# A change to a kernel

A Trainium2 kernel in raw Bass. Each change is traced through the code before it is run; then its result is given, and at the end why.

## The inputs

From the reference program:

~~~python
kernel_name = 'mk_adaln_attn_ffn_d1_seqx_r8_685fd6'
~~~

The reference program's inputs, by name, type and shape:

~~~text
x: float32 [128, 32, 256]
cond_2048: float32 [128, 256]
L0_cond_W_ih: float32 [256, 768]
L0_cond_W_hh: float32 [256, 768]
L0_cond_b_ih: float32 [768]
L0_cond_b_hh: float32 [768]
L0_attn_Wq: float32 [256, 256]
L0_attn_bq: float32 [256]
L0_attn_Wk: float32 [256, 256]
L0_attn_bk: float32 [256]
L0_attn_Wv: float32 [256, 256]
L0_attn_bv: float32 [256]
L0_attn_Wo: float32 [256, 256]
L0_attn_bo: float32 [256]
L0_cond2_coupling: float32 [256, 256]
L0_cond2_bias: float32 [256]
L0_ffn_w_gate: float32 [832, 256]
L0_ffn_w_up: float32 [832, 256]
L0_ffn_w_down: float32 [256, 832]
~~~

## The kernel

This version passes the check below. Parts that the changes do not touch are left out, as marked.

~~~python
import math
from contextlib import ExitStack
import concourse.bass as bass
from concourse import mybir
F32 = mybir.dt.float32
BF16 = mybir.dt.bfloat16
FP16 = mybir.dt.float16
F32R = mybir.dt.float32r
ALU = mybir.AluOpType
ACT = mybir.ActivationFunctionType
X = mybir.AxisListType.X
T = 32
B = 128
NI = 832
NK = 7
DT = 0.01
EPSILON = 0.08
ALPHA = 0.7
BETA = 0.8
CLAMP = 20.0
HALF = 1536.0
MAGIC = 12582912.0 + 0x6600
TINY = 1e-5
# ... lines 24 to 34 left out
def build(nc, xT, condT, wih, whh, bih, bhh, wq, wk, wv, wo, bqkvo, coupT, cbias, wgT, wuT, wdT, out):
    c = DT / 2
    K1 = EPSILON * c
    A = K1 * BETA
    SH = ALPHA / BETA
    n2 = 1 - A + A * A
    n3 = 1 - 2 * A * n2
    U = 3 / K1
# ... lines 43 to 46 left out
    horner = (decay / n3, n3 / (2 * n2), n2 / (1 - A), 2 * (1 - A))
# ... lines 48 to 50 left out
    with ExitStack() as ctx:
        def sb(name, shape, dt=F32):
            return ctx.enter_context(nc.sbuf_tensor(name, shape, dt))
        def sem(name):
            return ctx.enter_context(nc.semaphore(name))
        PS = ctx.enter_context(nc.psum_tensor("PS", [128, 8, 512], F32))
        x_s = sb("x_s", [128, 2, T * B])
        h_s = sb("h_s", [128, 2, T * B])
        q_s = sb("q_s", [128, 2, T * B])
        k_s = sb("k_s", [128, 2, T * B])
# ... lines 61 to 69 left out
        ident = sb("ident", [128, 128])
        identh = sb("identh", [128, 128], FP16)
        ones = sb("ones", [128, 128])
# ... lines 73 to 75 left out
        mag = sb("mag", [128, 2])
# ... lines 77 to 79 left out
        two = lambda a: a.rearrange("p (m n) -> p m n", m=2)
        raw = lambda a: a.bitcast(F32R)
        flat = lambda a: a.rearrange("p k n -> p (k n)")
        cm = lambda a, m: a[:, m * 128:(m + 1) * 128]
# ... lines 84 to 88 left out
        wg_q = halves(wrk[:, 0:832].bitcast(BF16))
        wu_q = halves(h_s[:, 0, 0:832].bitcast(BF16))
        wd_q = h_s[:, 0, 1344:2240].bitcast(BF16).rearrange("p (k n) -> p k n", k=NK)
# ... lines 92 to 103 left out
        PR, PN, PZ = PS[:, 0, 0:256], PS[:, 1, 0:256], PS[:, 2, 0:256]
# ... lines 105 to 109 left out
        PT = [big[:, 2048 + 2048 * r:4096 + 2048 * r].rearrange("p (u n) -> p u n", u=16) for r in range(2)]
# ... lines 111 to 130 left out
        id_q1, id_s2, id_z3 = (take(128) for _ in range(3))
        qn = [take(256) for _ in range(2)]
        pn = [take(256) for _ in range(2)]
        qs = [take(256) for _ in range(3)]
        th = take(256)
        w_ = take(256)
        u3, uz, v1, W3, WZ, dq, t1, t2, t3, t4 = (take(256) for _ in range(10))
        qf = take(256)
        ob = [take(256) for _ in range(2)]
        sg = take(NI)
        hN = [take(NI) for _ in range(2)]
        hf = take(NK * 128)
        sm_ = take(64)
        wvec = take(8)
        qiT = halves(take(128).bitcast(BF16))
        hqT = take(NK * 64).bitcast(BF16).rearrange("p (k n) -> p k n", k=NK)
        bfh = lambda bank, a, n: PS[:, bank, a:a + n // 2].bitcast(FP16)
        low = lambda a: a.bitcast(FP16).rearrange("p (n two) -> p n two", two=2)[:, :, 0]
        PQ, sqP = PS[:, 0:2, 0:128], PS[:, 4, 0:256]
        pg, po, ph = PS[:, 2:4, 0:416], PS[:, 5, 0:256], bfh(7, 0, NK * 128)
        pq, px, pqi = PS[:, 6, 0:256], PS[:, 5, 256:512], bfh(6, 256, 256)
        drive = k_s[:, 0, 1792:3840].rearrange("p (r k n) -> p r k n", r=2, k=2)
        I_at = lambda t: drive[:, t // 4 % 2, :, t % 4 * B:(t % 4 + 1) * B]
        x1n = [k_s[:, 1, 1792 + 256 * r:2048 + 256 * r] for r in range(2)]
        drive_done = lambda t: 2 * (t // 4) + 4 if t else 2
        by416 = lambda a: a.rearrange("p (s n) -> p s n", s=2)
        q_at = lambda i, a, n=1: sm_[:, 8 * (i % 4) + a:8 * (i % 4) + a + n]
        h_at = lambda i, a, n=1: sm_[:, 32 + 8 * (i % 4) + a:32 + 8 * (i % 4) + a + n]
        wide = lambda a, n: a.broadcast_to([128, n])
        pk = [min(128, NI - k * 128) for k in range(NK)]
# ... lines 161 to 172 left out
        s_ar, s_u, s_v, s_az, s_a, s_h = (sem(n) for n in ("s_ar", "s_u", "s_v", "s_az", "s_a", "s_h"))
# ... lines 174 to 180 left out
        s_mx, s_sm, s_sum, s_ri, s_P, s_PT, s_F, s_add = (
            sem(n) for n in ("s_mx", "s_sm", "s_sum", "s_ri", "s_P", "s_PT", "s_F", "s_add"))
        s_wz, s_abs, s_wsum, s_wmean, s_wrec, s_wrnd, s_wtop, s_wq, s_wd = (
            sem(n) for n in ("s_wz", "s_abs", "s_wsum", "s_wmean", "s_wrec", "s_wrnd", "s_wtop", "s_wq", "s_wd"))
        s_q0, s_cb, s_mag, s_cp = sem("s_q0"), sem("s_cb"), sem("s_mag"), sem("s_cp")
        s_x1t, s_x1k, s_dr = sem("s_x1t"), sem("s_x1k"), sem("s_dr")
        s_th, s_sq, s_w, s_ps, s_next, s_seed = (sem(n) for n in ("s_th", "s_sq", "s_w", "s_ps", "s_next", "s_seed"))
        s_t3, s_t4, s_p, s_q = (sem(n) for n in ("s_t3", "s_t4", "s_p", "s_q"))
        s_u3, s_uz, s_v1, s_W3, s_WZ, s_dq, s_t1, s_t2 = (
            sem(n) for n in ("s_u3", "s_uz", "s_v1", "s_W3", "s_WZ", "s_dq", "s_t1", "s_t2"))
        s_turnq, s_turnqi, s_gate, s_up, s_turnh, s_down = (
            sem(n) for n in ("s_turnq", "s_turnqi", "s_gate", "s_up", "s_turnh", "s_down"))
        s_red, s_tq, s_s1, s_hN, s_mxh, s_thh, s_s2, s_osc, s_out, s_wvec = (
            sem(n) for n in ("s_red", "s_tq", "s_s1", "s_hN", "s_mxh", "s_thh", "s_s2", "s_osc", "s_out", "s_wvec"))
        s_qf, s_qiT, s_sg, s_hf, s_hqT = (sem(n) for n in ("s_qf", "s_qiT", "s_sg", "s_hf", "s_hqT"))
        s_st = [sem("s_st0"), sem("s_st1")]
        first, at_step, last, number = bulk_units()
        numbered = {n: u for u, n in number.items()}
        def slot_free(e, u):
# ... lines 200 to 206 left out
        def sync(sp):
# ... lines 208 to 232 left out
            sp.dma_start(wo_s, kp(wo)).then_inc(ld_wo, 16)
            sp.wait_ge(s_Vp, 8)
            sp.dma_start(coup, kp(coupT)).then_inc(ld_coup, 16)
            for i, w in enumerate((wgT, wuT)):
                sp.dma_start(halves(w_src[i]), kp(w)).then_inc(ld_w[i], 16)
            wdv = stages[2].rearrange("p (k n) -> p k n", k=NK)
            sp.dma_start(wdv[:, 0:6], wdT[0:768, :].rearrange("(k p) n -> p k n", p=128)).then_inc(ld_wd, 16)
            sp.dma_start(wdv[0:64, 6], wdT[768:832, :]).then_inc(ld_wd, 16)
            for i in range(T):
                sp.wait_ge(s_out, i + 1)
                sp.dma_start(out[:, i, :], ob[i % 2]).then_inc(s_st[i % 2], 16)
            sp.wait_ge(s_st[0], 16 * 16)
            sp.wait_ge(s_st[1], 16 * 16)
        def tensor(pe):
            def bulk_unit(u):
# ... lines 248 to 272 left out
                for i, (y, x) in enumerate(passes):
                    r = pe.matmul(p, y, x, start=i == 0, stop=i == len(passes) - 1)
                r.then_inc(s_bulk, 1)
            pe.wait_ge(s_const, 1)
            for i in range(8):
                pe.matmul(PS[:, 0, 0:128], ones[:, :], ones[:, :], start=True, stop=True)
            pe.wait_ge(ld_x0[0], 32)
            for u in first:
                bulk_unit(u)
# ... lines 282 to 294 left out
                    r.then_inc(done, 1)
                for u in at_step[t]:
                    bulk_unit(u)
            pe.wait_ge(s_hi, T)
            for u in last:
                w, m = divmod(u[2], 2)
                ms = slice(m * 128, (m + 1) * 128)
# ... lines 302 to 395 left out
            def add(m, w, x):
                return pe.matmul(PS[:, m, 0:128], w, x, start=False, stop=True, skip_group_check=True)
            def coupled(slot, scale=None, x=None):
                pe.wait_ge(s_seed, 2 * slot + 1)
                pe.wait_ge(s_th, 2 * slot + 1)
                add(0, coupU[:, 0, 0:128], cm(th, 0))
                pe.wait_ge(s_seed, 2 * slot + 2)
                add(1, coupU[:, 0, 128:256], cm(th, 0))
                pe.wait_ge(s_th, 2 * slot + 2)
                for m in range(2):
                    r = add(m, coupU[:, 1, m * 128:(m + 1) * 128], cm(th, 1))
                    if x is not None:
                        r = add(m, scale, cm(x, m))
                    r.then_inc(s_ps, 1)
            pe.wait_ge(s_cp, 4)
            for t in range(T + 4):
                rk = t < T
                if 0 <= t - 1 < T:
                    i = t - 1
                    if i:
                        pe.wait_ge(s_qiT, i)
                    for k in range(2):
                        pe.wait_ge(s_q, 2 * i + k + 1)
                        r = pe.transpose(cm(pq, k), cm(qn[t % 2], k), ident[:, :])
                    r.then_inc(s_turnq, 1)
                if rk:
                    coupled(4 * t)
                if 0 <= t - 3 < T:
                    i = t - 3
                    if i:
                        pe.wait_ge(s_hqT, i)
                    pe.wait_ge(s_hf, i + 1)
                    for k in range(NK):
                        r = pe.transpose(ph[:, k * 128:(k + 1) * 128], low(hf[:, k * 128:(k + 1) * 128]), identh[:, :])
                    r.then_inc(s_turnh, 1)
                if rk:
                    coupled(4 * t + 1, id_q1, qn[t % 2])
                if 0 <= t - 1 < T:
                    pe.wait_ge(s_qf, t)
                    for k in range(2):
                        r = pe.transpose(cm(pqi, k), low(cm(qf, k)), identh[:, :])
                    r.then_inc(s_turnqi, 1)
                if 0 <= t - 3 < T:
                    i = t - 3
                    if i:
                        pe.wait_ge(s_osc, i)
                        pe.wait_ge(s_x1k, i)
                    else:
                        pe.wait_ge(s_wd, 1)
                    pe.wait_ge(s_hqT, i + 1)
                    for k in range(NK):
                        r = pe.matmul(po, hqT[0:pk[k], k, :], wd_q[0:pk[k], k, :], start=k == 0, stop=k == NK - 1)
                    r.then_inc(s_down, 1)
                if rk:
                    coupled(4 * t + 2, id_s2, qs[0])
                if 0 <= t - 1 < T:
                    i = t - 1
                    if i:
                        pe.wait_ge(s_hN, 2 * i)
                    else:
                        pe.wait_ge(s_wq, 1)
                    pe.wait_ge(s_qiT, i + 1)
                    for g in range(2):
                        for k in range(2):
                            r = pe.matmul(pg[:, g], qiT[:, k, :], wg_q[:, k, g * 416:(g + 1) * 416],
                                          start=k == 0, stop=k == 1)
                    r.then_inc(s_gate, 1)
                if 0 <= t - 2 < T:
                    i = t - 2
                    if i == 0:
                        pe.wait_ge(s_add, 16)
                    else:
                        pe.wait_ge(s_x1k, i)
                    if i >= 2:
                        pe.wait_ge(s_osc, i - 1)
                    for k in range(2):
                        r = pe.transpose(cm(px, k), x_s[:, k, i * B:(i + 1) * B], ident[:, :])
                    r.then_inc(s_x1t, 1)
                if rk:
                    coupled(4 * t + 3, id_z3, qs[1])
                if 0 <= t - 1 < T:
                    i = t - 1
                    if i == 0:
                        pe.wait_ge(s_wq, 2)
                    pe.wait_ge(s_sg, i + 1)
                    for g in range(2):
                        for k in range(2):
                            r = pe.matmul(pg[:, g], qiT[:, k, :], wu_q[:, k, g * 416:(g + 1) * 416],
                                          start=k == 0, stop=k == 1)
                    r.then_inc(s_up, 1)
        def scalar(ac):
            def gi_out(u):
                kind, n, m = u
                if n == 0 and m == 0:
                    ac.wait_ge(s_bg, 2)
                ac.wait_ge(s_bulk, number[u] + 1)
                ac.activation(gi[:, n % 2, m, :], bulk_bank(u), ACT.Identity, bias=bg[:, m:m + 1]).then_inc(s_gi, 1)
            ac.wait_ge(s_const, 1)
            ac.activation(wsum[:, 3:4], ones[:, 0:1], ACT.Sigmoid)
# ... lines 495 to 576 left out
            def drive_block(n, k, a=0, b=512):
                ac.activation(drive[:, n % 2, k, a:b], x_s[:, k, n * 512 + a:n * 512 + b], ACT.Identity,
                              bias=cb[:, k:k + 1], scale=U).then_inc(s_dr, 1)
            def stage(slot):
                s = slot % 4
                src = qn[slot // 4 % 2] if s == 0 else qs[s - 1]
                for m in range(2):
                    if slot == 0:
                        ac.wait_ge(s_q0, 1)
                    elif s == 0:
                        ac.wait_ge(s_q, slot // 2 - 1 + m)
                    else:
                        ac.wait_ge(s_next, 2 * slot - 1 + m)
                    ac.activation(cm(th, m), cm(src, m), ACT.Tanh).then_inc(s_th, 1)
                if slot == 0:
                    ac.wait_ge(s_F, 16)
                ac.activation(sqP, src, ACT.Square, scale=math.sqrt(cube[s])).then_inc(s_sq, 1)
            for t in range(T + 4):
                rk = t < T
                if rk:
                    stage(4 * t)
                if t == 0:
                    weight_round(2)
                    ac.wait_ge(s_cb, 1)
                    ac.wait_ge(s_add, 16)
                    for k in range(2):
                        drive_block(0, k, 0, 128)
                    for k in range(2):
                        drive_block(0, k, 128, 512)
                if 0 <= t - 3 < T:
                    i = t - 3
                    ac.wait_ge(s_s2, i + 1)
                    ac.activation(hf[:, 0:NI], hN[i % 2], ACT.Identity, scale=h_at(i, 4), bias=mag[:, 0:1]).then_inc(s_hf, 1)
                if rk:
                    stage(4 * t + 1)
                if 0 <= t - 1 < T:
                    i = t - 1
                    if i == 0:
                        ac.wait_ge(s_mag, 2)
                    ac.wait_ge(s_s1, i + 1)
                    ac.activation(qf, pq, ACT.Identity, scale=q_at(i, 4), bias=mag[:, 0:1]).then_inc(s_qf, 1)
                if 0 <= t - 3 < T:
                    ac.wait_ge(s_turnh, t - 2)
                    ac.activation(hqT, ph.rearrange("p (k n) -> p k n", k=NK), ACT.Copy, bias=-HALF).then_inc(s_hqT, 1)
                if rk:
                    stage(4 * t + 2)
                if 0 <= t - 1 < T:
                    ac.wait_ge(s_turnqi, t)
                    ac.activation(qiT, pqi.rearrange("p (k n) -> p k n", k=2), ACT.Copy, bias=-HALF).then_inc(s_qiT, 1)
                if 0 <= t - 3 < T:
                    i = t - 3
                    if i >= 2:
                        ac.wait_ge(s_out, i - 1)
                    ac.wait_ge(s_x1t, i + 1)
                    ac.wait_ge(s_down, i + 1)
                    ac.activation(x1n[i % 2], px, ACT.Copy).then_inc(s_x1k, 1)
                n, k = divmod(t + 3, 4)
                if k < 2 and n < 8:
                    if n >= 2:
                        ac.wait_ge(s_seed, 8 * (4 * n - 5) + 4)
                        ac.wait_ge(s_WZ, 4 * n - 4)
                    drive_block(n, k)
                if rk:
                    stage(4 * t + 3)
                if 0 <= t - 1 < T:
                    i = t - 1
                    ac.wait_ge(s_tq, i + 1)
                    ac.wait_ge(s_gate, i + 1)
                    ac.activation(by416(sg), pg, ACT.Silu, scale=q_at(i, 2)).then_inc(s_sg, 1)
                if 0 <= t - 3 < T:
                    i = t - 3
                    if i >= 2:
                        ac.wait_ge(s_st[i % 2], 16 * (i // 2))
                    ac.wait_ge(s_down, i + 1)
                    ac.wait_ge(s_x1t, min(i + 2, T))
                    ac.activation(ob[i % 2], po, ACT.Copy, scale=h_at(i, 2)).then_inc(s_osc, 1)
        def vector(ve):
            ve.memset(mag[:, :], MAGIC).then_inc(s_mag, 1)
            ve.wait_ge(ld_b, 32)
            ve.tensor_tensor(bg[:, 0:4], bi[:, 0:4], bh[:, 0:4], ALU.add).then_inc(s_bg, 1)
            ve.tensor_copy(bg[:, 4:6], bi[:, 4:6]).then_inc(s_bg, 1)
            for i in range(3):
# ... lines 659 to 762 left out
            def residual(i, m):
                xd = x_s[:, m, :].rearrange("p (t b) -> p t b", b=B)[:, :, 16 * i:16 * i + 16]
                ve.wait_ge(s_o, 2 * i + m + 1)
                ve.scalar_tensor_tensor(xd, PS[:, out_bank(i, m), :].rearrange("p (b t) -> p t b", t=T),
                                        ba[:, 3, m:m + 1], xd, ALU.add, ALU.add).then_inc(s_add, 1)
# ... lines 768 to 777 left out
            def weight_quant(w):
                ve.wait_ge(s_wtop, w + 1)
                ve.tensor_scalar(w_dst[w], w_dst[w], -1.0, None, ALU.max).then_inc(s_wd if w == 2 else s_wq, 1)
# ... lines 781 to 823 left out
            def seed_1(t):
                if t:
                    ve.wait_ge(s_p, t)
                else:
                    ve.wait_ge(s_add, 16)
                ve.wait_ge(s_dr, drive_done(t))
                for m in range(2):
                    if t:
                        ve.wait_ge(s_next, 8 * t - 1 + m)
                    ve.tensor_tensor(PS[:, m, 0:128], I_at(t)[:, m], cm(pn[t % 2], m), ALU.subtract).then_inc(s_seed, 1)
            def seed_2(t):
                for m in range(2):
                    ve.wait_ge(s_next, 8 * t + 1 + m)
                    ve.scalar_tensor_tensor(PS[:, m, 0:128], cm(pn[t % 2], m), -(1 - A), I_at(t)[:, m], ALU.mult,
                                            ALU.add).then_inc(s_seed, 1)
            def seed_3(t):
                ve.wait_ge(s_W3, t + 1)
                for m in range(2):
                    ve.wait_ge(s_next, 8 * t + 3 + m)
                    ve.scalar_tensor_tensor(PS[:, m, 0:128], cm(qn[t % 2], m), (1 + 2 * A * kap) / (2 * c4), cm(W3, m),
                                            ALU.mult, ALU.add).then_inc(s_seed, 1)
            def seed_4(t):
                ve.wait_ge(s_dq, t + 1)
                ve.wait_ge(s_WZ, t + 1)
                for m in range(2):
                    ve.wait_ge(s_next, 8 * t + 5 + m)
                    ve.scalar_tensor_tensor(PS[:, m, 0:128], cm(dq, m), 1 / c4, cm(WZ, m), ALU.mult,
                                            ALU.add).then_inc(s_seed, 1)
            def cubic(slot, src):
                s = slot % 4
                ve.wait_ge(s_sq, slot + 1)
                ve.scalar_tensor_tensor(w_, sqP, cube[s] * own[s], src, ALU.subtract, ALU.mult).then_inc(s_w, 1)
            def nexts(slot, dst):
                ve.wait_ge(s_w, slot + 1)
                for m in range(2):
                    ve.wait_ge(s_ps, 2 * slot + m + 1)
                    ve.scalar_tensor_tensor(dst(m), PS[:, m, 0:128], of_ps[slot % 4], cm(w_, m), ALU.mult,
                                            ALU.subtract).then_inc(s_next, 1)
            cubic(0, qn[0])
            residual(7, 0)
            residual(7, 1)
            for t in range(T + 4):
                q = qn[t % 2]
                rk = t < T
                def product(i, g):
                    at = slice(g * 416, (g + 1) * 416)
                    ve.scalar_tensor_tensor(hN[i % 2][:, at], pg[:, g], q_at(i, 3), sg[:, at], ALU.mult,
                                            ALU.mult).then_inc(s_hN, 1)
                if rk:
                    seed_1(t)
                if 0 <= t - 2 < T:
                    i = t - 2
                    if i >= 2:
                        ve.wait_ge(s_hf, i - 1)
                    ve.wait_ge(s_up, i + 1)
                    product(i, 0)
                if 0 <= t - 1 < T:
                    i = t - 1
                    ve.wait_ge(s_turnq, i + 1)
                    ve.tensor_reduce(q_at(i, 0), pq, X, ALU.max, apply_absolute_value=True).then_inc(s_red, 1)
                if 0 < t < T:
                    cubic(4 * t, q)
                if 0 <= t - 1 < T:
                    ve.wait_ge(s_red, t)
                    if t == 1:
                        ve.wait_ge(s_wvec, 3)
                    ve.scalar_tensor_tensor(q_at(i, 1, 3), wide(q_at(i, 0), 3), TINY, wvec[:, 0:3], ALU.max,
                                            ALU.mult).then_inc(s_tq, 1)
                if rk:
                    nexts(4 * t, lambda m: cm(qs[0], m))
                if rk:
                    seed_2(t)
                if 0 <= t - 1 < T:
                    ve.wait_ge(s_tq, t)
                    ve.reciprocal(q_at(t - 1, 4), q_at(t - 1, 1)).then_inc(s_s1, 1)
                if t == 0:
                    weight_top(2)
                if t < T - 1:
                    ve.wait_ge(s_t1, t + 1)
                    ve.wait_ge(s_next, 8 * t + 2)
                    ve.scalar_tensor_tensor(t2, t1, horner[1], qs[0], ALU.mult, ALU.add).then_inc(s_t2, 1)
                if 0 <= t - 2 < T:
                    product(t - 2, 1)
                if rk:
                    cubic(4 * t + 1, qs[0])
                    nexts(4 * t + 1, lambda m: cm(qs[1], m))
                if rk:
                    seed_3(t)
                if t == 0:
                    weight_quant(2)
                if 0 <= t - 2 < T:
                    i = t - 2
                    ve.wait_ge(s_hN, 2 * i + 2)
                    ve.tensor_reduce(h_at(i, 0), hN[i % 2], X, ALU.max, apply_absolute_value=True).then_inc(s_mxh, 1)
                if rk:
                    cubic(4 * t + 2, qs[1])
                if 0 <= t - 2 < T:
                    ve.wait_ge(s_mxh, i + 1)
                    ve.scalar_tensor_tensor(h_at(i, 1, 2), wide(h_at(i, 0), 2), TINY, wvec[:, 3:5], ALU.max,
                                            ALU.mult).then_inc(s_thh, 1)
                if rk:
                    nexts(4 * t + 2, lambda m: cm(qs[2], m))
                if rk:
                    seed_4(t)
                if t < T - 1:
                    ve.wait_ge(s_t2, t + 1)
                    ve.wait_ge(s_next, 8 * t + 4)
                    ve.scalar_tensor_tensor(t3, t2, horner[2], qs[1], ALU.mult, ALU.add).then_inc(s_t3, 1)
                if 0 <= t - 2 < T:
                    ve.wait_ge(s_thh, i + 1)
                    ve.reciprocal(h_at(i, 4), h_at(i, 1)).then_inc(s_s2, 1)
                if t < T - 1:
                    ve.wait_ge(s_t3, t + 1)
                    ve.wait_ge(s_next, 8 * t + 6)
                    ve.scalar_tensor_tensor(t4, t3, horner[3], qs[2], ALU.mult, ALU.add).then_inc(s_t4, 1)
                if rk:
                    cubic(4 * t + 3, qs[2])
                    nexts(4 * t + 3, lambda m: PS[:, m, 128:256])
                    for m in range(2):
                        ve.wait_ge(s_next, 8 * t + 7 + m)
                        ve.tensor_scalar(cm(qn[(t + 1) % 2], m), PS[:, m, 128:256], CLAMP, -CLAMP, ALU.min,
                                         ALU.max).then_inc(s_q, 1)
        def gpsimd(po_):
            po_.memset(ones[:, :], 1.0).then_inc(s_const, 1)
            po_.memset(ident[:, :], 0.0).then_inc(s_const, 1)
            po_.wait_ge(s_const, 2)
            po_.affine_select(out=ident[:, :], in_=ident[:, :], compare_op=ALU.not_equal, fill=1.0, base=0,
# ... lines 951 to 972 left out
            for i in range(9):
                if i < 7:
# ... lines 975 to 980 left out
                    po_.wait_ge(s_vhi, i + 1)
                    po_.tensor_tensor(raw(lo), src, hi, ALU.subtract).then_inc(s_split, 1)
                if i == 8:
                    po_.wait_ge(ld_coup, 16)
                    po_.wait_ge(s_Vp, 16)
                    po_.tensor_scalar(coupU, coup, U, 0.0, ALU.mult, ALU.add).then_inc(s_cp, 1)
                    for dst, f in ((id_q1, (1 - kap) / c4), (id_s2, -kap / c4), (id_z3, (2 - 2 * kap) / c4)):
                        po_.tensor_scalar(dst, ident[:, :], f, 0.0, ALU.mult, ALU.add).then_inc(s_cp, 1)
            for t in range(T + 4):
                p, q = pn[t % 2], qn[t % 2]
                if t < T:
                    if t:
                        po_.wait_ge(s_p, t)
                    else:
                        po_.wait_ge(s_q0, 1)
                    if t < T - 1:
                        po_.tensor_scalar(v1, p, horner[0], 0.0, ALU.mult, ALU.add).then_inc(s_v1, 1)
                    po_.tensor_scalar(u3, p, -n2, 0.0, ALU.mult, ALU.add).then_inc(s_u3, 1)
                    po_.wait_ge(s_seed, 8 * t + 2)
                    if t < T - 1:
                        if t:
                            po_.wait_ge(s_q, 2 * t)
                        po_.wait_ge(s_v1, t + 1)
                        po_.tensor_tensor(t1, v1, q, ALU.add).then_inc(s_t1, 1)
                    po_.tensor_scalar(uz, p, -n3, 0.0, ALU.mult, ALU.add).then_inc(s_uz, 1)
                    if t < T - 1:
                        po_.wait_ge(s_t2, t + 1)
                    else:
                        po_.wait_ge(s_seed, 8 * t + 4)
                    po_.wait_ge(s_dr, drive_done(t))
                    po_.wait_ge(s_u3, t + 1)
                    po_.tensor_tensor(two(W3), two(u3), I_at(t), ALU.add).then_inc(s_W3, 1)
                    po_.tensor_tensor(dq, qs[0], q, ALU.subtract).then_inc(s_dq, 1)
                    po_.wait_ge(s_seed, 8 * t + 6)
                    po_.wait_ge(s_uz, t + 1)
                    po_.tensor_tensor(two(WZ), two(uz), I_at(t), ALU.add).then_inc(s_WZ, 1)
                if 0 <= t - 4 < T:
                    i = t - 4
                    po_.wait_ge(s_x1k, i + 1)
                    po_.wait_ge(s_osc, i + 1)
                    po_.tensor_tensor(ob[i % 2], ob[i % 2], x1n[i % 2], ALU.add).then_inc(s_out, 1)
                if t < T - 1:
                    po_.wait_ge(s_t4, t + 1)
                    po_.tensor_scalar(pn[(t + 1) % 2], t4, (CLAMP - SH) * U, (-CLAMP - SH) * U, ALU.min,
                                      ALU.max).then_inc(s_p, 1)
        block = ctx.enter_context(nc.Block())
        block.tensor(tensor)
        block.scalar(scalar)
        block.vector(vector)
        block.gpsimd(gpsimd)
        block.sync(sync)
def kernel(x, cond_2048, L0_cond_W_ih, L0_cond_W_hh, L0_cond_b_ih, L0_cond_b_hh, L0_attn_Wq, L0_attn_bq,
# ... lines 1033 to 1038 left out
    def cols(b):
        return np.asarray(b).reshape(-1, 128).T
# ... lines 1041 to 1053 left out
    args = [nc.dram_tensor(k, v.shape, mb.dt.from_np(v.dtype), kind="ExternalInput").ap() for k, v in arrays.items()]
    out = nc.dram_tensor("out", (128, 32, 256), mb.dt.float32, kind="ExternalOutput").ap()
# ... lines 1056 to 1059 left out
~~~

## The check

Each version is built for the chip and then run in the instruction-level simulator with its race detector on. The run must end, and the outputs must be finite and agree with the reference within bounds. A version can fail by a data race, a semaphore race, a deadlock, NaN or inf, wrong values, a read of memory that it has not written, or a refusal by the build. The simulator fills memory that was never written with NaN and refuses most reads of bytes that still belong to an earlier tile. The race detector takes semaphore waits and drains, with what follows from them, as order. Queue order serves between TensorE's matmuls and transposes, except in the row-tile case below; on another engine it does not order a compute instruction's write after an earlier compute instruction's read, whatever the distance. It also counts as data races, when nothing orders them, two engines on one PSUM bank and 32-partition quadrant, reads included; two matmuls from different row tiles of one tiling mode into one bank and quadrant; and two Pool instructions in which different Q7 cores both read or both write the same 16 partitions, the cores being counted from each operand's start partition. A wait on an engine's compute instruction covers its earlier compute instructions. Most reads of SBUF or PSUM bytes last written under another tensor's name are refused, padding included.

## Change 1, to the kernel above

~~~diff
--- before.py
+++ after.py
@@ -148,6 +148,9 @@
         low = lambda a: a.bitcast(FP16).rearrange("p (n two) -> p n two", two=2)[:, :, 0]
         PQ, sqP = PS[:, 0:2, 0:128], PS[:, 4, 0:256]
         pg, po, ph = PS[:, 2:4, 0:416], PS[:, 5, 0:256], bfh(7, 0, NK * 128)
+        z_gate, z_px, z_po = PS[:, 0:2, 0:416], PS[:, 4, :].rearrange("p (r n) -> p r n", r=2), PS[:, 2, 0:256]
+        z_ph = bfh(6, 0, 3 * 128)
+        x1z = k_s[:, 1, 2304:2816].rearrange("p (r n) -> p r n", r=2)
         pq, px, pqi = PS[:, 6, 0:256], PS[:, 5, 256:512], bfh(6, 256, 256)
         drive = k_s[:, 0, 1792:3840].rearrange("p (r k n) -> p r k n", r=2, k=2)
         I_at = lambda t: drive[:, t // 4 % 2, :, t % 4 * B:(t % 4 + 1) * B]
@@ -193,6 +196,7 @@
         s_red, s_tq, s_s1, s_hN, s_mxh, s_thh, s_s2, s_osc, s_out, s_wvec = (
             sem(n) for n in ("s_red", "s_tq", "s_s1", "s_hN", "s_mxh", "s_thh", "s_s2", "s_osc", "s_out", "s_wvec"))
         s_qf, s_qiT, s_sg, s_hf, s_hqT = (sem(n) for n in ("s_qf", "s_qiT", "s_sg", "s_hf", "s_hqT"))
+        s_outv, s_hqTv, s_x1v = sem("s_outv"), sem("s_hqTv"), sem("s_x1v")
         s_st = [sem("s_st0"), sem("s_st1")]
         first, at_step, last, number = bulk_units()
         numbered = {n: u for u, n in number.items()}
@@ -239,7 +243,10 @@
             sp.dma_start(wdv[:, 0:6], wdT[0:768, :].rearrange("(k p) n -> p k n", p=128)).then_inc(ld_wd, 16)
             sp.dma_start(wdv[0:64, 6], wdT[768:832, :]).then_inc(ld_wd, 16)
             for i in range(T):
-                sp.wait_ge(s_out, i + 1)
+                if i < T - 3:
+                    sp.wait_ge(s_out, i + 1)
+                else:
+                    sp.wait_ge(s_outv, i - T + 4)
                 sp.dma_start(out[:, i, :], ob[i % 2]).then_inc(s_st[i % 2], 16)
             sp.wait_ge(s_st[0], 16 * 16)
             sp.wait_ge(s_st[1], 16 * 16)
@@ -273,9 +280,11 @@
                 for i, (y, x) in enumerate(passes):
                     r = pe.matmul(p, y, x, start=i == 0, stop=i == len(passes) - 1)
                 r.then_inc(s_bulk, 1)
+            def keep_warm(bank, n):
+                for i in range(n):
+                    pe.matmul(PS[:, bank, 0:128], ones[:, :], ones[:, :], start=True, stop=True)
             pe.wait_ge(s_const, 1)
-            for i in range(8):
-                pe.matmul(PS[:, 0, 0:128], ones[:, :], ones[:, :], start=True, stop=True)
+            keep_warm(0, 8)
             pe.wait_ge(ld_x0[0], 32)
             for u in first:
                 bulk_unit(u)
@@ -295,6 +304,8 @@
                     r.then_inc(done, 1)
                 for u in at_step[t]:
                     bulk_unit(u)
+            pe.wait_ge(s_ar, T)
+            keep_warm(0, 8)
             pe.wait_ge(s_hi, T)
             for u in last:
                 w, m = divmod(u[2], 2)
@@ -407,10 +418,11 @@
                     if x is not None:
                         r = add(m, scale, cm(x, m))
                     r.then_inc(s_ps, 1)
+            pe.wait_ge(s_add, 13)
+            keep_warm(7, 9)
             pe.wait_ge(s_cp, 4)
-            for t in range(T + 4):
-                rk = t < T
-                if 0 <= t - 1 < T:
+            for t in range(T):
+                if t >= 1:
                     i = t - 1
                     if i:
                         pe.wait_ge(s_qiT, i)
@@ -418,9 +430,10 @@
                         pe.wait_ge(s_q, 2 * i + k + 1)
                         r = pe.transpose(cm(pq, k), cm(qn[t % 2], k), ident[:, :])
                     r.then_inc(s_turnq, 1)
-                if rk:
-                    coupled(4 * t)
-                if 0 <= t - 3 < T:
+                coupled(4 * t)
+                if t == 0:
+                    keep_warm(7, 3)
+                if t >= 3:
                     i = t - 3
                     if i:
                         pe.wait_ge(s_hqT, i)
@@ -428,14 +441,15 @@
                     for k in range(NK):
                         r = pe.transpose(ph[:, k * 128:(k + 1) * 128], low(hf[:, k * 128:(k + 1) * 128]), identh[:, :])
                     r.then_inc(s_turnh, 1)
-                if rk:
-                    coupled(4 * t + 1, id_q1, qn[t % 2])
-                if 0 <= t - 1 < T:
+                coupled(4 * t + 1, id_q1, qn[t % 2])
+                if t == 0:
+                    keep_warm(7, 3)
+                if t >= 1:
                     pe.wait_ge(s_qf, t)
                     for k in range(2):
                         r = pe.transpose(cm(pqi, k), low(cm(qf, k)), identh[:, :])
                     r.then_inc(s_turnqi, 1)
-                if 0 <= t - 3 < T:
+                if t >= 3:
                     i = t - 3
                     if i:
                         pe.wait_ge(s_osc, i)
@@ -446,9 +460,10 @@
                     for k in range(NK):
                         r = pe.matmul(po, hqT[0:pk[k], k, :], wd_q[0:pk[k], k, :], start=k == 0, stop=k == NK - 1)
                     r.then_inc(s_down, 1)
-                if rk:
-                    coupled(4 * t + 2, id_s2, qs[0])
-                if 0 <= t - 1 < T:
+                coupled(4 * t + 2, id_s2, qs[0])
+                if t == 0:
+                    keep_warm(7, 3)
+                if t >= 1:
                     i = t - 1
                     if i:
                         pe.wait_ge(s_hN, 2 * i)
@@ -460,7 +475,7 @@
                             r = pe.matmul(pg[:, g], qiT[:, k, :], wg_q[:, k, g * 416:(g + 1) * 416],
                                           start=k == 0, stop=k == 1)
                     r.then_inc(s_gate, 1)
-                if 0 <= t - 2 < T:
+                if t >= 2:
                     i = t - 2
                     if i == 0:
                         pe.wait_ge(s_add, 16)
@@ -471,9 +486,10 @@
                     for k in range(2):
                         r = pe.transpose(cm(px, k), x_s[:, k, i * B:(i + 1) * B], ident[:, :])
                     r.then_inc(s_x1t, 1)
-                if rk:
-                    coupled(4 * t + 3, id_z3, qs[1])
-                if 0 <= t - 1 < T:
+                coupled(4 * t + 3, id_z3, qs[1])
+                if t == 0:
+                    keep_warm(7, 3)
+                if t >= 1:
                     i = t - 1
                     if i == 0:
                         pe.wait_ge(s_wq, 2)
@@ -483,6 +499,63 @@
                             r = pe.matmul(pg[:, g], qiT[:, k, :], wu_q[:, k, g * 416:(g + 1) * 416],
                                           start=k == 0, stop=k == 1)
                     r.then_inc(s_up, 1)
+            def turn_middle(i):
+                pe.wait_ge(s_hqT, i)
+                pe.wait_ge(s_hf, i + 1)
+                for k in range(NK):
+                    r = pe.transpose(ph[:, k * 128:(k + 1) * 128], low(hf[:, k * 128:(k + 1) * 128]), identh[:, :])
+                r.then_inc(s_turnh, 1)
+            def down(i):
+                pe.wait_ge(s_hqT, i + 1)
+                for k in range(NK):
+                    r = pe.matmul(po, hqT[0:pk[k], k, :], wd_q[0:pk[k], k, :], start=k == 0, stop=k == NK - 1)
+                r.then_inc(s_down, 1)
+            pe.wait_ge(s_qiT, T - 1)
+            for k in range(2):
+                pe.wait_ge(s_q, 2 * (T - 1) + k + 1)
+                r = pe.transpose(cm(pq, k), cm(qn[T % 2], k), ident[:, :])
+            r.then_inc(s_turnq, 1)
+            turn_middle(T - 3)
+            pe.wait_ge(s_qf, T)
+            for k in range(2):
+                r = pe.transpose(cm(pqi, k), low(cm(qf, k)), identh[:, :])
+            r.then_inc(s_turnqi, 1)
+            for i in range(2):
+                for k in range(2):
+                    r = pe.transpose(z_px[:, i, k * 128:(k + 1) * 128], x_s[:, k, (T - 2 + i) * B:(T - 1 + i) * B],
+                                     ident[:, :])
+            r.then_inc(s_x1t, 1)
+            pe.wait_ge(s_qiT, T)
+            for g in range(2):
+                for k in range(2):
+                    r = pe.matmul(z_gate[:, g], qiT[:, k, :], wg_q[:, k, g * 416:(g + 1) * 416], start=k == 0, stop=k == 1)
+                r.then_inc(s_gate, 1)
+            pe.wait_ge(s_hN, 2 * (T - 1))
+            for g in range(2):
+                for k in range(2):
+                    r = pe.matmul(pg[:, g], qiT[:, k, :], wu_q[:, k, g * 416:(g + 1) * 416], start=k == 0, stop=k == 1)
+                r.then_inc(s_up, 1)
+            pe.wait_ge(s_osc, T - 3)
+            pe.wait_ge(s_x1v, 1)
+            down(T - 3)
+            turn_middle(T - 2)
+            pe.wait_ge(s_outv, 1)
+            down(T - 2)
+            pe.wait_ge(s_hqT, T - 1)
+            for n, ks in enumerate((range(4), range(4, NK))):
+                pe.wait_ge(s_hf, T + n)
+                for k in ks:
+                    to = z_ph[:, (k - 4) * 128:(k - 3) * 128] if n else ph[:, k * 128:(k + 1) * 128]
+                    r = pe.transpose(to, low(hf[:, k * 128:(k + 1) * 128]), identh[:, :])
+                r.then_inc(s_turnh, 1)
+            pe.wait_ge(s_hN, 2 * T)
+            pe.wait_ge(s_hqTv, 1)
+            for k in (4, 5, 6):
+                pe.matmul(z_po, hqT[0:pk[k], k, :], wd_q[0:pk[k], k, :], start=k == 4, stop=False)
+            pe.wait_ge(s_hqT, T)
+            for k in range(4):
+                r = pe.matmul(z_po, hqT[0:pk[k], k, :], wd_q[0:pk[k], k, :], start=False, stop=k == 3)
+            r.then_inc(s_down, 1)
         def scalar(ac):
             def gi_out(u):
                 kind, n, m = u
@@ -591,10 +664,8 @@
                 if slot == 0:
                     ac.wait_ge(s_F, 16)
                 ac.activation(sqP, src, ACT.Square, scale=math.sqrt(cube[s])).then_inc(s_sq, 1)
-            for t in range(T + 4):
-                rk = t < T
-                if rk:
-                    stage(4 * t)
+            for t in range(T):
+                stage(4 * t)
                 if t == 0:
                     weight_round(2)
                     ac.wait_ge(s_cb, 1)
@@ -603,27 +674,25 @@
                         drive_block(0, k, 0, 128)
                     for k in range(2):
                         drive_block(0, k, 128, 512)
-                if 0 <= t - 3 < T:
+                if t >= 3:
                     i = t - 3
                     ac.wait_ge(s_s2, i + 1)
                     ac.activation(hf[:, 0:NI], hN[i % 2], ACT.Identity, scale=h_at(i, 4), bias=mag[:, 0:1]).then_inc(s_hf, 1)
-                if rk:
-                    stage(4 * t + 1)
-                if 0 <= t - 1 < T:
+                stage(4 * t + 1)
+                if t >= 1:
                     i = t - 1
                     if i == 0:
                         ac.wait_ge(s_mag, 2)
                     ac.wait_ge(s_s1, i + 1)
                     ac.activation(qf, pq, ACT.Identity, scale=q_at(i, 4), bias=mag[:, 0:1]).then_inc(s_qf, 1)
-                if 0 <= t - 3 < T:
+                if t >= 3:
                     ac.wait_ge(s_turnh, t - 2)
                     ac.activation(hqT, ph.rearrange("p (k n) -> p k n", k=NK), ACT.Copy, bias=-HALF).then_inc(s_hqT, 1)
-                if rk:
-                    stage(4 * t + 2)
-                if 0 <= t - 1 < T:
+                stage(4 * t + 2)
+                if t >= 1:
                     ac.wait_ge(s_turnqi, t)
                     ac.activation(qiT, pqi.rearrange("p (k n) -> p k n", k=2), ACT.Copy, bias=-HALF).then_inc(s_qiT, 1)
-                if 0 <= t - 3 < T:
+                if t >= 3:
                     i = t - 3
                     if i >= 2:
                         ac.wait_ge(s_out, i - 1)
@@ -636,20 +705,45 @@
                         ac.wait_ge(s_seed, 8 * (4 * n - 5) + 4)
                         ac.wait_ge(s_WZ, 4 * n - 4)
                     drive_block(n, k)
-                if rk:
-                    stage(4 * t + 3)
-                if 0 <= t - 1 < T:
+                stage(4 * t + 3)
+                if t >= 1:
                     i = t - 1
                     ac.wait_ge(s_tq, i + 1)
                     ac.wait_ge(s_gate, i + 1)
                     ac.activation(by416(sg), pg, ACT.Silu, scale=q_at(i, 2)).then_inc(s_sg, 1)
-                if 0 <= t - 3 < T:
+                if t >= 3:
                     i = t - 3
                     if i >= 2:
                         ac.wait_ge(s_st[i % 2], 16 * (i // 2))
                     ac.wait_ge(s_down, i + 1)
                     ac.wait_ge(s_x1t, min(i + 2, T))
                     ac.activation(ob[i % 2], po, ACT.Copy, scale=h_at(i, 2)).then_inc(s_osc, 1)
+            def middle(i, a=0, b=NI):
+                ac.wait_ge(s_s2, i + 1)
+                ac.activation(hf[:, a:b], hN[i % 2][:, a:b], ACT.Identity, scale=h_at(i, 4),
+                              bias=mag[:, 0:1]).then_inc(s_hf, 1)
+            def middle_turned(i):
+                ac.wait_ge(s_down, i)
+                ac.wait_ge(s_turnh, i + 1)
+                ac.activation(hqT, ph.rearrange("p (k n) -> p k n", k=NK), ACT.Copy, bias=-HALF).then_inc(s_hqT, 1)
+            middle(T - 3)
+            ac.wait_ge(s_s1, T)
+            ac.activation(qf, pq, ACT.Identity, scale=q_at(T - 1, 4), bias=mag[:, 0:1]).then_inc(s_qf, 1)
+            ac.wait_ge(s_turnqi, T)
+            ac.activation(qiT, pqi.rearrange("p (k n) -> p k n", k=2), ACT.Copy, bias=-HALF).then_inc(s_qiT, 1)
+            middle_turned(T - 3)
+            ac.wait_ge(s_hN, 2 * (T - 1))
+            for g in range(2):
+                ac.wait_ge(s_gate, T + g)
+                ac.activation(sg[:, g * 416:(g + 1) * 416], z_gate[:, g], ACT.Silu, scale=q_at(T - 1, 2)).then_inc(s_sg, 1)
+            middle(T - 2)
+            middle_turned(T - 2)
+            middle(T - 1, 0, 512)
+            middle(T - 1, 512, NI)
+            ac.wait_ge(s_down, T - 1)
+            ac.wait_ge(s_turnh, T)
+            ac.activation(hqT[:, 0:4], ph[:, 0:512].rearrange("p (k n) -> p k n", k=4), ACT.Copy,
+                          bias=-HALF).then_inc(s_hqT, 1)
         def vector(ve):
             ve.memset(mag[:, :], MAGIC).then_inc(s_mag, 1)
             ve.wait_ge(ld_b, 32)
@@ -862,38 +956,34 @@
             cubic(0, qn[0])
             residual(7, 0)
             residual(7, 1)
-            for t in range(T + 4):
+            for t in range(T):
                 q = qn[t % 2]
-                rk = t < T
                 def product(i, g):
                     at = slice(g * 416, (g + 1) * 416)
                     ve.scalar_tensor_tensor(hN[i % 2][:, at], pg[:, g], q_at(i, 3), sg[:, at], ALU.mult,
                                             ALU.mult).then_inc(s_hN, 1)
-                if rk:
-                    seed_1(t)
-                if 0 <= t - 2 < T:
+                seed_1(t)
+                if t >= 2:
                     i = t - 2
                     if i >= 2:
                         ve.wait_ge(s_hf, i - 1)
                     ve.wait_ge(s_up, i + 1)
                     product(i, 0)
-                if 0 <= t - 1 < T:
+                if t >= 1:
                     i = t - 1
                     ve.wait_ge(s_turnq, i + 1)
                     ve.tensor_reduce(q_at(i, 0), pq, X, ALU.max, apply_absolute_value=True).then_inc(s_red, 1)
-                if 0 < t < T:
+                if t:
                     cubic(4 * t, q)
-                if 0 <= t - 1 < T:
+                if t >= 1:
                     ve.wait_ge(s_red, t)
                     if t == 1:
                         ve.wait_ge(s_wvec, 3)
                     ve.scalar_tensor_tensor(q_at(i, 1, 3), wide(q_at(i, 0), 3), TINY, wvec[:, 0:3], ALU.max,
                                             ALU.mult).then_inc(s_tq, 1)
-                if rk:
-                    nexts(4 * t, lambda m: cm(qs[0], m))
-                if rk:
-                    seed_2(t)
-                if 0 <= t - 1 < T:
+                nexts(4 * t, lambda m: cm(qs[0], m))
+                seed_2(t)
+                if t >= 1:
                     ve.wait_ge(s_tq, t)
                     ve.reciprocal(q_at(t - 1, 4), q_at(t - 1, 1)).then_inc(s_s1, 1)
                 if t == 0:
@@ -902,47 +992,84 @@
                     ve.wait_ge(s_t1, t + 1)
                     ve.wait_ge(s_next, 8 * t + 2)
                     ve.scalar_tensor_tensor(t2, t1, horner[1], qs[0], ALU.mult, ALU.add).then_inc(s_t2, 1)
-                if 0 <= t - 2 < T:
+                if t >= 2:
                     product(t - 2, 1)
-                if rk:
-                    cubic(4 * t + 1, qs[0])
-                    nexts(4 * t + 1, lambda m: cm(qs[1], m))
-                if rk:
-                    seed_3(t)
+                cubic(4 * t + 1, qs[0])
+                nexts(4 * t + 1, lambda m: cm(qs[1], m))
+                seed_3(t)
                 if t == 0:
                     weight_quant(2)
-                if 0 <= t - 2 < T:
+                if t >= 2:
                     i = t - 2
                     ve.wait_ge(s_hN, 2 * i + 2)
                     ve.tensor_reduce(h_at(i, 0), hN[i % 2], X, ALU.max, apply_absolute_value=True).then_inc(s_mxh, 1)
-                if rk:
-                    cubic(4 * t + 2, qs[1])
-                if 0 <= t - 2 < T:
+                cubic(4 * t + 2, qs[1])
+                if t >= 2:
                     ve.wait_ge(s_mxh, i + 1)
                     ve.scalar_tensor_tensor(h_at(i, 1, 2), wide(h_at(i, 0), 2), TINY, wvec[:, 3:5], ALU.max,
                                             ALU.mult).then_inc(s_thh, 1)
-                if rk:
-                    nexts(4 * t + 2, lambda m: cm(qs[2], m))
-                if rk:
-                    seed_4(t)
+                nexts(4 * t + 2, lambda m: cm(qs[2], m))
+                seed_4(t)
                 if t < T - 1:
                     ve.wait_ge(s_t2, t + 1)
                     ve.wait_ge(s_next, 8 * t + 4)
                     ve.scalar_tensor_tensor(t3, t2, horner[2], qs[1], ALU.mult, ALU.add).then_inc(s_t3, 1)
-                if 0 <= t - 2 < T:
+                if t >= 2:
                     ve.wait_ge(s_thh, i + 1)
                     ve.reciprocal(h_at(i, 4), h_at(i, 1)).then_inc(s_s2, 1)
                 if t < T - 1:
                     ve.wait_ge(s_t3, t + 1)
                     ve.wait_ge(s_next, 8 * t + 6)
                     ve.scalar_tensor_tensor(t4, t3, horner[3], qs[2], ALU.mult, ALU.add).then_inc(s_t4, 1)
-                if rk:
-                    cubic(4 * t + 3, qs[2])
-                    nexts(4 * t + 3, lambda m: PS[:, m, 128:256])
-                    for m in range(2):
-                        ve.wait_ge(s_next, 8 * t + 7 + m)
-                        ve.tensor_scalar(cm(qn[(t + 1) % 2], m), PS[:, m, 128:256], CLAMP, -CLAMP, ALU.min,
-                                         ALU.max).then_inc(s_q, 1)
+                cubic(4 * t + 3, qs[2])
+                nexts(4 * t + 3, lambda m: PS[:, m, 128:256])
+                for m in range(2):
+                    ve.wait_ge(s_next, 8 * t + 7 + m)
+                    ve.tensor_scalar(cm(qn[(t + 1) % 2], m), PS[:, m, 128:256], CLAMP, -CLAMP, ALU.min,
+                                     ALU.max).then_inc(s_q, 1)
+            def middle_scale(i):
+                ve.wait_ge(s_hN, 2 * i + 2)
+                ve.tensor_reduce(h_at(i, 0), hN[i % 2], X, ALU.max, apply_absolute_value=True).then_inc(s_mxh, 1)
+                ve.wait_ge(s_mxh, i + 1)
+                ve.scalar_tensor_tensor(h_at(i, 1, 2), wide(h_at(i, 0), 2), TINY, wvec[:, 3:5], ALU.max,
+                                        ALU.mult).then_inc(s_thh, 1)
+                ve.wait_ge(s_thh, i + 1)
+                ve.reciprocal(h_at(i, 4), h_at(i, 1)).then_inc(s_s2, 1)
+            def put_out(i, down, x1):
+                ve.wait_ge(s_down, i + 1)
+                ve.wait_ge(s_st[i % 2], 16 * (i // 2))
+                ve.scalar_tensor_tensor(ob[i % 2], down, h_at(i, 2), x1, ALU.mult, ALU.add).then_inc(s_outv, 1)
+            i = T - 1
+            ve.wait_ge(s_turnq, T)
+            ve.tensor_reduce(q_at(i, 0), pq, X, ALU.max, apply_absolute_value=True).then_inc(s_red, 1)
+            ve.wait_ge(s_red, T)
+            ve.scalar_tensor_tensor(q_at(i, 1, 3), wide(q_at(i, 0), 3), TINY, wvec[:, 0:3], ALU.max,
+                                    ALU.mult).then_inc(s_tq, 1)
+            ve.wait_ge(s_tq, T)
+            ve.reciprocal(q_at(i, 4), q_at(i, 1)).then_inc(s_s1, 1)
+            ve.wait_ge(s_osc, T - 3)
+            ve.wait_ge(s_x1t, T - 2)
+            ve.tensor_copy(x1n[(T - 3) % 2], px).then_inc(s_x1v, 1)
+            ve.wait_ge(s_up, T - 1)
+            ve.wait_ge(s_hf, T - 3)
+            product(T - 2, 0)
+            product(T - 2, 1)
+            middle_scale(T - 2)
+            ve.wait_ge(s_x1t, T - 1)
+            ve.tensor_copy(x1z, z_px).then_inc(s_x1v, 1)
+            ve.wait_ge(s_hf, T - 2)
+            for g in range(2):
+                ve.wait_ge(s_up, T + g)
+                ve.wait_ge(s_sg, T + g)
+                product(T - 1, g)
+            middle_scale(T - 1)
+            ve.wait_ge(s_x1v, 2)
+            put_out(T - 3, po, x1n[(T - 3) % 2])
+            put_out(T - 2, po, x1z[:, 0])
+            ve.wait_ge(s_turnh, T + 1)
+            ve.tensor_scalar(hqT[:, 4:NK], z_ph.rearrange("p (k n) -> p k n", k=3), HALF, None,
+                             ALU.subtract).then_inc(s_hqTv, 1)
+            put_out(T - 1, z_po, x1z[:, 1])
         def gpsimd(po_):
             po_.memset(ones[:, :], 1.0).then_inc(s_const, 1)
             po_.memset(ident[:, :], 0.0).then_inc(s_const, 1)
@@ -986,35 +1113,34 @@
                     po_.tensor_scalar(coupU, coup, U, 0.0, ALU.mult, ALU.add).then_inc(s_cp, 1)
                     for dst, f in ((id_q1, (1 - kap) / c4), (id_s2, -kap / c4), (id_z3, (2 - 2 * kap) / c4)):
                         po_.tensor_scalar(dst, ident[:, :], f, 0.0, ALU.mult, ALU.add).then_inc(s_cp, 1)
-            for t in range(T + 4):
+            for t in range(T):
                 p, q = pn[t % 2], qn[t % 2]
-                if t < T:
+                if t:
+                    po_.wait_ge(s_p, t)
+                else:
+                    po_.wait_ge(s_q0, 1)
+                if t < T - 1:
+                    po_.tensor_scalar(v1, p, horner[0], 0.0, ALU.mult, ALU.add).then_inc(s_v1, 1)
+                po_.tensor_scalar(u3, p, -n2, 0.0, ALU.mult, ALU.add).then_inc(s_u3, 1)
+                po_.wait_ge(s_seed, 8 * t + 2)
+                if t < T - 1:
                     if t:
-                        po_.wait_ge(s_p, t)
-                    else:
-                        po_.wait_ge(s_q0, 1)
-                    if t < T - 1:
-                        po_.tensor_scalar(v1, p, horner[0], 0.0, ALU.mult, ALU.add).then_inc(s_v1, 1)
-                    po_.tensor_scalar(u3, p, -n2, 0.0, ALU.mult, ALU.add).then_inc(s_u3, 1)
-                    po_.wait_ge(s_seed, 8 * t + 2)
-                    if t < T - 1:
-                        if t:
-                            po_.wait_ge(s_q, 2 * t)
-                        po_.wait_ge(s_v1, t + 1)
-                        po_.tensor_tensor(t1, v1, q, ALU.add).then_inc(s_t1, 1)
-                    po_.tensor_scalar(uz, p, -n3, 0.0, ALU.mult, ALU.add).then_inc(s_uz, 1)
-                    if t < T - 1:
-                        po_.wait_ge(s_t2, t + 1)
-                    else:
-                        po_.wait_ge(s_seed, 8 * t + 4)
-                    po_.wait_ge(s_dr, drive_done(t))
-                    po_.wait_ge(s_u3, t + 1)
-                    po_.tensor_tensor(two(W3), two(u3), I_at(t), ALU.add).then_inc(s_W3, 1)
-                    po_.tensor_tensor(dq, qs[0], q, ALU.subtract).then_inc(s_dq, 1)
-                    po_.wait_ge(s_seed, 8 * t + 6)
-                    po_.wait_ge(s_uz, t + 1)
-                    po_.tensor_tensor(two(WZ), two(uz), I_at(t), ALU.add).then_inc(s_WZ, 1)
-                if 0 <= t - 4 < T:
+                        po_.wait_ge(s_q, 2 * t)
+                    po_.wait_ge(s_v1, t + 1)
+                    po_.tensor_tensor(t1, v1, q, ALU.add).then_inc(s_t1, 1)
+                po_.tensor_scalar(uz, p, -n3, 0.0, ALU.mult, ALU.add).then_inc(s_uz, 1)
+                if t < T - 1:
+                    po_.wait_ge(s_t2, t + 1)
+                else:
+                    po_.wait_ge(s_seed, 8 * t + 4)
+                po_.wait_ge(s_dr, drive_done(t))
+                po_.wait_ge(s_u3, t + 1)
+                po_.tensor_tensor(two(W3), two(u3), I_at(t), ALU.add).then_inc(s_W3, 1)
+                po_.tensor_tensor(dq, qs[0], q, ALU.subtract).then_inc(s_dq, 1)
+                po_.wait_ge(s_seed, 8 * t + 6)
+                po_.wait_ge(s_uz, t + 1)
+                po_.tensor_tensor(two(WZ), two(uz), I_at(t), ALU.add).then_inc(s_WZ, 1)
+                if t >= 4:
                     i = t - 4
                     po_.wait_ge(s_x1k, i + 1)
                     po_.wait_ge(s_osc, i + 1)
@@ -1023,6 +1149,10 @@
                     po_.wait_ge(s_t4, t + 1)
                     po_.tensor_scalar(pn[(t + 1) % 2], t4, (CLAMP - SH) * U, (-CLAMP - SH) * U, ALU.min,
                                       ALU.max).then_inc(s_p, 1)
+            i = T - 4
+            po_.wait_ge(s_x1k, i + 1)
+            po_.wait_ge(s_osc, i + 1)
+            po_.tensor_tensor(ob[i % 2], ob[i % 2], x1n[i % 2], ALU.add).then_inc(s_out, 1)
         block = ctx.enter_context(nc.Block())
         block.tensor(tensor)
         block.scalar(scalar)
~~~

### Trace

1. Hunks in order, T = 32.
- New views: `z_gate` banks 0–1, `z_px` bank 4, `z_po` bank 2, `z_ph` bank 6 (words 0:192), `x1z` = `k_s[:, 1, 2304:2816]`.
- New semaphores `s_outv`, `s_hqTv`, `s_x1v`.
- sync: stores 29–31 wait on `s_outv` 1–3.
- `keep_warm` matmuls: bank 0 after `s_ar >= 32`; bank 7 after `s_add >= 13` and four times in trip 0.
- TensorE, ScalarE, VectorE, GpSimd loops cut to `range(T)`, each given a hand-written tail.

2. Counts at loop end. TensorE: `s_turnq`, `s_turnqi`, `s_gate`, `s_up` 31; `s_turnh`, `s_down` 29; `s_x1t` 30. ScalarE: `s_hf`, `s_hqT`, `s_x1k`, `s_osc` 29; `s_qf`, `s_qiT`, `s_sg` 31. VectorE: `s_hN` 60, `s_s2` 30, `s_s1` 31, `s_q` 64. GpSimd: `s_out` 28, and 29 after its tail.

3. Do the warm-up matmuls collide? The increments of `s_ar`, bank 0's users in that phase, `out_bank` and bank 7's earlier users are left out. In the printed lines bank 7 is `ph`, first written at t = 3 on the same queue. Its transposes overwrite. Bank 0 gets `start=True` writes to 0:128 before the later phases, whose bank use is unseen.

4. Can the tail finish?
- TensorE q transpose: `s_qiT >= 31`, `s_q >= 63, 64`, gives `s_turnq` 32. VectorE then reaches `s_s1` 32.
- ScalarE `middle(29)` needs `s_s2 >= 30`, gives `s_hf` 30, then `s_qf` 32. `turn_middle(29)` gives `s_turnh` 30, then `s_turnqi` 32, `s_x1t` 31.
- ScalarE gives `s_qiT` 32, `s_hqT` 30. TensorE gives `s_gate` 32, 33.
- VectorE `x1n` copy needs `s_osc >= 29`, `s_x1t >= 30`; the products give `s_hN` 62, `s_s2` 31.
- TensorE gives `s_up` 32, 33, `down(29)` gives `s_down` 30. ScalarE gives `s_sg` 32, 33, `s_hf` 31. `s_turnh` 31, `s_hqT` 31 follow.
- VectorE gives `s_hN` 64, `s_s2` 32, `put_out(29)` needs `s_st[1] >= 224` (store 27), gives `s_outv` 1. `down(30)` gives `s_down` 31.
- `s_hf` 32, 33; `s_turnh` 32, 33. `put_out(30)` needs `s_st[0] >= 240`, store 28, released by `s_out` 29. `s_hqTv` 1, `s_hqT` 32, `s_down` 32, `put_out(31)` needs store 29 (`s_st[1] >= 240`).
Every wait is reachable and each semaphore has one incrementing engine.

5. Bank 6. VectorE reduces `pq` before ScalarE reads it (`s_s1 >= 32`); the `pqi` transposes wait `s_qf >= 32`. `z_ph` is written after `s_qiT >= 32`, which follows ScalarE's last read of the bank. VectorE reads it behind `s_turnh >= 33`. Ordered throughout.

6. Banks 0–1. `z_gate` matmuls follow `s_q >= 64`, the last VectorE access there. ScalarE reads bank g behind `s_gate >= 32 + g`, while TensorE can only be writing the other bank. The scale `q_at(31, 2)` precedes `s_s1` 32, already waited on.

7. Bank 4. ScalarE's last `sqP` write precedes `s_qf` 32. VectorE's last `cubic` read precedes `s_q` 64. Both waits come before the `z_px` transposes, and the copy waits `s_x1t >= 31`. `x1z` starts at 2304, where `x1n[1]` ends; it is written before `s_x1v >= 2` releases its readers. The extent of `take` and earlier users of that range are left out.

8. Banks 2–3 and `sg`. `product(30, ·)` needs `sg` of step 30, `s_sg` 31. VectorE waits on `s_up >= 31`, and those matmuls waited `s_sg >= 31`, so the order follows. ScalarE rewrites `sg` behind `s_hN >= 62`; TensorE rewrites `pg` behind the same. `product(31, 0)` reads bank 2 while TensorE may write bank 3, different banks. `z_po` waits `s_hN >= 64`. Its group has `start` at k = 4 only and no other matmul enters bank 2 in between.

9. Bank 5. VectorE reads `px` (step 29) behind `s_osc >= 29`, ScalarE's last read of `po`, and that read followed `s_down >= 29`. `down(29)` waits `s_x1v >= 1`; `down(30)` waits `s_outv >= 1`. The bank has one engine at a time.

10. `x1n[1]` write by VectorE: is GpSimd's read of `x1n[1]` for step 27 complete? That read increments `s_out` to 28 in GpSimd trip 31. The removed ScalarE block held `ac.wait_ge(s_out, i - 1)`, which at i = 29 is `s_out >= 28`. The new lines are `ve.wait_ge(s_osc, T - 3)`, `ve.wait_ge(s_x1t, T - 2)`, then the copy.
- Through ScalarE: its last such wait is trip 31, i = 28, `s_out >= 27`. `s_osc` 29 also follows `s_st[0] >= 16 * 14 = 224`, the fourteenth even store, store 26, which waited `s_out >= 27`.
- Through GpSimd: VectorE's last waits are `s_dq >= 32` and `s_WZ >= 32` in `seed_4(31)`. In GpSimd trip 31 the `WZ` instruction is issued before the `ob` add of step 27, so it does not cover that add. `s_p` is last waited at 31, from trip 30, covering step 26.
- Through TensorE: `s_turnq` 32 and `s_x1t` 30 derive from `s_qiT`, `s_q`, `s_x1k`, `s_osc`, `s_sg`, all of which carry at most `s_out` 27. TensorE waits on GpSimd only through `s_const` and `s_cp` in the printed lines.
- `s_st[1] >= 224`, which does cover `s_out` 28, is first waited in `put_out(29)`, after the copy.
So `ve.tensor_copy(x1n[(T - 3) % 2], px)` writes `k_s[:, 1, 2048:2304]` with no chain from `po_.tensor_tensor(ob[1], ob[1], x1n[1], ...)` of step 27. This is a write after a read on another engine, unordered.

11. `hf`, `hN`, `hqT`.
- `middle(29)` rewrites `hf` after ScalarE waited `s_turnh >= 29` in trip 31; `middle(30)` after 30; `middle(31)` after 31.
- `hN[0]` rewrite: last reader `s_hf` 29, waited. `hN[1]`: `s_hf >= 30`, waited.
- `hqT` rewrites wait `s_down >= i`; the final one `s_down >= 31`. VectorE's `hqT[:, 4:7]` write follows `put_out(30)`'s `s_down >= 31`, and `s_turnh` 33 follows `s_hqT >= 31`.
- `ph` rewrites wait `s_hqT >= 29, 30, 31`. The last ScalarE read of bank 7 overlaps only writes to bank 6.
No gap here.

12. Scales and `ob`. `h_at(30)` and `h_at(31)` reuse slots of steps 26 and 27, last read before `s_osc` 29. `ob` rewrites wait for their stores. Each new VectorE instruction has one PSUM tensor input and writes SBUF.

13. Weighing. The tail completes by count and every PSUM bank closes. The one printed fault is step 10: the moved `x1n[1]` copy lost `s_out >= 28`. In time the GpSimd add probably finishes first, but the detector goes by semaphore chains and none exists on any schedule. The warm-up matmuls rest on unseen lines and could add an earlier conflict of the same class. The forecast is a data race on `x1n[1]`.

Verdict before the run: it fails with a data race (chance of passing: 7 in 100).

### Result

The version failed with a data race.

~~~text
RaceCondition: Single-core race (core 0)
WRITE(k_s) without proper synchronization with prior op READ(k_s) which is Pool instruction #401, but this WRITE is only synchronized with Pool instructions through #400.
Prior Instruction I-11291 :  PL TensorTensor wait:S[s_osc]>=28 out=[dt.float32@q_s_set+2304:[[8192, 128], [1, 256]]] in=[dt.float32@q_s_set+2304:[[8192, 128], [1, 256]], dt.float32@k_s_set+6144:[[8192, 128], [1, 256]]] op=AluOpType.add  update:S[s_out]++1
Current Instruction I-10370 : DVE TensorCopy wait:S[s_x1t]>=30 out=[dt.float32@k_s_set+6144:[[8192, 128], [1, 256]]] in=[dt.float32@PS_set+2816:[[4096, 128], [1, 256]]]  update:S[s_x1v]++1
~~~

## Trying a fix

Step 10 found it. The Pool TensorTensor (#401) waits `s_osc` >= 28: the step 27 add reading `x1n[1]`, printed as `k_s` offset 6144 = 4096 + 2048. The DVE TensorCopy waits `s_x1t` >= 30 and is ordered only through #400. It needs `s_out` >= 28, that is `T - 4`.

~~~diff
--- before.py
+++ after.py
@@ -1050,4 +1050,5 @@
             ve.wait_ge(s_osc, T - 3)
             ve.wait_ge(s_x1t, T - 2)
+            ve.wait_ge(s_out, T - 4)
             ve.tensor_copy(x1n[(T - 3) % 2], px).then_inc(s_x1v, 1)
             ve.wait_ge(s_up, T - 1)
~~~

`s_out` reaches 28 exactly when the step 27 add completes, so the copy now follows that read. The add needs only `s_x1k` and `s_osc` at 28 and earlier VectorE work, so no cycle arises. The later increment to 29 comes from the same Pool queue after the counted ones. What remains is a second conflict hidden behind left-out lines: the warm-up banks or earlier users of `x1z`. The other printed tail accesses close, so passing is likely. Chance of passing: 84 in 100.

The patched version passed the check.

The run confirms that `ve.wait_ge(s_out, T - 4)` orders the copy after the read; the patched version was not run on a chip. The patch cures the fault and keeps the whole change. It gives up the overlap of the copy, and of VectorE's work behind it, with the step 27 add. Waiting `s_st[1]` for 224 there would also serve, but later. The forecast's "needs only" is false: GpSimd's queue also waits on ScalarE through `po_.wait_ge(s_dr, drive_done(t))`.

## Why change 1 failed

The rule is the check's, repeated by the message: a write after another engine's read needs a semaphore chain. In the passing kernel ScalarE wrote the slot for step 29 behind `ac.wait_ge(s_out, i - 1)`; the move to VectorE dropped that protection.

The hazard is real on a chip: the Trainium skill, "Trainium Architecture — The Big Picture", states that engines synchronize only through semaphores, so a late add would put step 29's residual into output 27 (not run).

The trace in hindsight. Step 10 decided it. Three side remarks are false, and none touches the verdict. Step 6 says that while ScalarE reads bank g TensorE can only be writing the other bank, but both engines go on behind `s_hN >= 62`, so the `wu_q` matmuls into `pg`, banks 2 and 3, can also overlap those reads; they are on other banks than the reads. Step 11 says ScalarE's last read of bank 7 overlaps only writes to bank 6, but the `z_po` matmuls for k = 4, 5, 6 into bank 2 are issued before `pe.wait_ge(s_hqT, T)` and can overlap it too, on another bank. Step 12 says each new VectorE instruction has one PSUM tensor input, but it is at most one: the three instructions of `middle_scale` read only SBUF. Step 3 rested on left-out lines for `s_ar`, `out_bank` and earlier users of banks 0 and 7; step 7 rested on them for `take` and the range behind `x1z`. The patched version keeps the warm-up matmuls and `x1z` as the change wrote them, so its pass settles both doubts for this check. Step 13's "probably finishes first" was a guess about timing, not run. The trace named no second fault, and the patched run showed none.

To carry over. When a write into a double-buffered slot moves to another engine in a hand-written loop tail, list the waits of the removed block and check that a chain still reaches the slot's last reader. A wait on an instruction issued just before that reader does not cover it.
